# A change to a kernel

A Trainium2 kernel in raw Bass. Each change is traced through the code before it is run; then its result is given, and at the end why.

## The inputs

From the reference program:

~~~python
kernel_name = 'mk_decoder_postln_d1_seqx_r4_54f300'
~~~

The reference program's inputs, by name, type and shape:

~~~text
x: float32 [1, 2048, 256]
ctx_1024: float32 [1, 1601, 256]
L0_attn_wq: float32 [256, 256]
L0_attn_bq: float32 [256]
L0_attn_wk: float32 [256, 256]
L0_attn_bk: float32 [256]
L0_attn_wv: float32 [256, 256]
L0_attn_bv: float32 [256]
L0_attn_wo: float32 [256, 256]
L0_attn_bo: float32 [256]
L0_xattn_learnable_matrix: float32 [256, 256]
L0_ffn_shared_w1: float32 [1024, 256]
L0_ffn_shared_w2: float32 [256, 1024]
L0_ffn_experts_w1: float32 [8, 1024, 256]
L0_ffn_experts_w2: float32 [8, 256, 1024]
L0_ffn_gate_w: float32 [8, 256]
~~~

## The kernel

This version passes the check below. Parts that the changes do not touch are left out, as marked.

~~~python
import numpy as np
import concourse.bass as bass
from concourse import mybir
from contextlib import ExitStack
S = 2048
D = 256
H = 16
DH = D // H
CTX = 1601
HID = 1024
NE = 8
P = 128
DC = D // P
NT = S // P
QB = 512
NQ = S // QB
TPQ = QB // P
# ... lines 18 to 21 left out
NX = NE + 1
WE = 2 * DC * HID
WU = NX * WE // H
TB = 2
TW = TB * P
MAX_TILES = 2 * S // TW + NE - 1
NSLOT = MAX_TILES * TW
ROW = D + 4
# ... lines 30 to 38 stand in the diff
PIECES = [(t, c, min(QB, (t + 1) * P - c)) for t in range(NT) for c in range(0, (t + 1) * P, QB)]
# ... lines 40 to 47 stand in the diff
    if not last:
        load = [[0, []] for _ in range(NQUAD - 2)]
        for n in sorted(range(NPIECE), key=lambda n: -PIECES[n][2]):
            least = min(load, key=lambda x: x[0])
            least[0] += PIECES[n][2] + 64
            least[1].append(n)
        for s, (_, mine) in enumerate(load):
            for k, n in enumerate(mine):
                quads[s][PLACES[len(mine)][k]].append(("piece", n))
        quads[NQUAD - 2][1].append(("max", 0))
    for half in range(2):
        quads[1 + half][1].insert(0, ("fold", half))
        quads[3 + half][1].insert(0, ("turn", half))
    return quads
RING = ring_order(False)
RING_OF_HEAD = [x for quad in RING for place in quad for x in place]
RING_OF_LAST = [x for quad in ring_order(True) for place in quad for x in place]
NENTRY = len(RING_OF_HEAD)
NFIRST = NRING
# ... lines 67 to 87 stand in the diff
def decoder_layer(nc, x, xT, ctx_n, ctxT, wq, wk, wv, wo, b_qk, bv, bo, lm, w_all, gT, out):
    f32, f16, bf16, u32 = mybir.dt.float32, mybir.dt.float16, mybir.dt.bfloat16, mybir.dt.uint32
    ALU = mybir.AluOpType
    ACT = mybir.ActivationFunctionType
    X = mybir.AxisListType.X
    q_split = nc.dram_tensor("q_split", (2, D, S), f16).ap()
    k_split = nc.dram_tensor("k_split", (2, D, S), f16).ap()
    w_split_d = nc.dram_tensor("w_split_d", (2, P, NX * WE), f16).ap()
    sorted_x = nc.dram_tensor("sorted_x", (NSLOT, ROW), f32).ap()
    by_token = nc.dram_tensor("by_token", (3 * S + NSLOT, D), f32).ap()
    whole = ExitStack()
    with whole:
        def keep(name, shape, dt):
            return whole.enter_context(nc.sbuf_tensor(name, shape, dt))
        rows = keep("rows", [P, NT, ROW], f32)
        res = rows[:, :, 0:D]
        mats = keep("mats", [P, 2 * DC * D], f32)
        wo_split = mats[:, 0:DC * D].bitcast(f16).rearrange("p (s c n) -> p s c n", s=2, c=DC)
        xm = mats[:, DC * D:].rearrange("p (c n) -> p c n", c=DC)
        gate_split = keep("gate_split", [P, 2, DC, NE], f16)
# ... lines 108 to 111 left out
        with ExitStack() as two:
            attn = two.enter_context(nc.sbuf_tensor("attn", [P, NT, DH + D], f32))
            with ExitStack() as three:
                bo_rows = three.enter_context(nc.sbuf_tensor("bo_rows", [P, D], f32))
# ... lines 116 to 127 stand in the diff
                w_scale = three.enter_context(nc.sbuf_tensor("w_scale", [P, 1], f32))
                no_token = three.enter_context(nc.sbuf_tensor("no_token", [P, 1, ROW], f32))
                stack_in = [three.enter_context(nc.semaphore(f"stack_in{n}")) for n in range(NSTACK)]
                max_in = three.enter_context(nc.semaphore("max_in"))
                project(nc, f32, f16, ALU, ACT, x, xT, ctx_n, ctxT, wq, wk, wv, wo, b_qk, bv, bo, lm, gT,
                        q_split, k_split, res, wo_split, xm, gate_split, bo_rows, ident32, eps_col,
                        attn, values, qstack, kstack, ident16, hide_keys, partial, X, neg_max, max_row,
                        hide_queries, zeros16, ones16, fold, w_scale, no_token, stack_in, max_in)
                attend(nc, f32, f16, bf16, ALU, ACT, X, q_split, k_split, w_all, w_split_d, res, bo_rows, ident32,
                       attn, values, qstack, kstack, ident16, hide_keys, partial, neg_max, max_row,
                       hide_queries, zeros16, ones16, fold, w_scale, no_token, sorted_x, stack_in, max_in)
            weights = two.enter_context(nc.sbuf_tensor("weights", [P, 2, NX * WE], f16))
            finish(nc, f32, f16, u32, ALU, ACT, X, rows, res, attn, mats, wo_split, xm, gate_split, ident32, eps_col, w_split_d,
                   weights, slot_of, column_of, sorted_x, by_token, out)
def project(nc, f32, f16, ALU, ACT, x, xT, ctx_n, ctxT, wq, wk, wv, wo, b_qk, bv, bo, lm, gT,
            q_split, k_split, res, wo_split, xm, gate_split, bo_rows, ident32, eps_col,
            attn, values, qstack, kstack, ident16, hide_keys, partial, X, neg_max, max_row,
            hide_queries, zeros16, ones16, fold, w_scale, no_token, stack_in, max_in):
    es = ExitStack()
    with es:
        def sb(name, shape, dt):
            return es.enter_context(nc.sbuf_tensor(name, shape, dt))
        def sem(name):
            return es.enter_context(nc.semaphore(name))
        xT_sb = sb("xT_sb", [P, DC, S], f32)
        x_split = sb("x_split", [P, 2, DC, S], f16)
        w_in = sb("w_in", [P, 4, DC, D], f32)
        w_split = sb("w_split", [P, 3, 2, DC, D], f16)
        g_in = sb("g_in", [P, DC, NE], f32)
        lm_sb = sb("lm_sb", [P, DC, D], f32)
        ctxT_sb = sb("ctxT_sb", [P, DC, CTX], f32)
# ... lines 159 to 164 stand in the diff
        qk16 = sb("qk16", [P, 4, 2, QB], f16)
        proj = [es.enter_context(nc.psum_tensor(f"proj{i}", [P, QB], f32)) for i in range(2)]
        vps = [es.enter_context(nc.psum_tensor(f"vps{i}", [P, D], f32)) for i in range(2)]
        tps = [es.enter_context(nc.psum_tensor(f"tps{i}", [P, D], f32)) for i in range(2)]
        mps = es.enter_context(nc.psum_tensor("mps", [P, DC, D], f32))
        xT_in = [sem(f"xT_in{q}") for q in range(NQ)]
        qk_w_in, vo_w_in, small_in, ctx_in, res_in = sem("qk_w_in"), sem("vo_w_in"), sem("small_in"), sem("ctx_in"), sem("res_in")
        piece_ready, piece_done = sem("piece_ready"), sem("piece_done")
# ... lines 173 to 179 stand in the diff
        bias_scaled = sem("bias_scaled")
        v_ready, v_done = sem("v_ready"), sem("v_done")
        t_ready, t_done, m_ready, m_copied = sem("t_ready"), sem("t_done"), sem("m_ready"), sem("m_copied")
        OTHERS = 4 * (NQ - 1) + 1
        block = es.enter_context(nc.Block())
        @block.sync
        def _(sp):
            for n, w in enumerate((wq, wk)):
                sp.dma_start(w_in[:, n], w.rearrange("(c p) n -> p c n", p=P)).then_inc(qk_w_in, 16)
            for q in range(NQ):
                cols = slice(q * QB, (q + 1) * QB)
                sp.dma_start(xT_sb[:, :, cols], xT[:, cols].rearrange("(c p) n -> p c n", p=P)).then_inc(xT_in[q], 16)
            for n, w in enumerate((wv, wo)):
                sp.dma_start(w_in[:, 2 + n], w.rearrange("(c p) n -> p c n", p=P)).then_inc(vo_w_in, 16)
            for q in range(NQ):
                for n in range(4):
                    sp.wait_ge(qk_lo, 4 * q + n + 1)
                    what, c = n // 2, n % 2
                    for half in range(2):
                        sp.dma_start((q_split, k_split)[what][half, c * P:(c + 1) * P, q * QB:(q + 1) * QB],
                                     qk16[:, n, half, :]).then_inc(qk_stored[n], 16)
# ... lines 201 to 206 left out
            load_stack(sp, qstack, kstack, q_split, k_split, 0, 0, stack_in[0])
            sp.dma_start(ctx_sb[:, 0:CT - 1, :], ctx_n[0:(CT - 1) * P, :].rearrange("(t p) d -> p t d", p=P)).then_inc(ctx_in, 16)
            sp.dma_start(ctx_sb[0:CLAST, CT - 1, :], ctx_n[(CT - 1) * P:CTX, :]).then_inc(ctx_in, 16)
            sp.dma_start(res, x.rearrange("(t p) d -> p t d", p=P)).then_inc(res_in, 16)
# ... lines 211 to 217 stand in the diff
            nc.scalar.dma_start(b_cols[:], b_qk).then_inc(small_in, 16)
            nc.scalar.dma_start(g_in[:], gT.rearrange("(c p) n -> p c n", p=P)).then_inc(small_in, 16)
            nc.scalar.dma_start(bo_rows[:], bo.partition_broadcast(P)).then_inc(small_in, 16)
# ... lines 221 to 223 left out
            def first_half_x(q):
                cols = slice(q * QB, (q + 1) * QB)
# ... lines 226 to 231 left out
            for g in range(4 * NQ):
# ... lines 233 to 243 left out
                nc.scalar.activation(qk32[:, g % 2], proj[g % 2][:], ACT.Identity,
                                     bias=bq_scaled[:, c:c + 1] if what == 0 else b_cols[:, 1, c:c + 1],
                                     scale=DH ** -0.5 if what == 0 else 1.0).then_inc(qk_copied, 1)
            for t in range(CT):
                n = P if t < CT - 1 else CLAST
                act.wait_ge(t_ready, t + 1)
# ... lines 250 to 275 stand in the diff
            nc.gpsimd.memset(w_scale[:], WSCALE).then_inc(pool_done, 1)
            nc.gpsimd.memset(fold[:], 0.0).then_inc(fold_set, 1)
            for r in range(P // VW):
                pool.wait_ge(fold_set, 1 + r)
                nc.gpsimd.affine_select(out=fold[:], in_=fold[:], compare_op=ALU.not_equal, fill=1.0,
                                        base=-VW * r, pattern=[[-1, VW]], channel_multiplier=1).then_inc(fold_set, 1)
# ... lines 282 to 292 stand in the diff
                dve.wait_ge(hi_done, n)
                nc.vector.tensor_tensor(lo, whole_, hi, ALU.subtract).then_inc(split_done, 1)
            def second_half_x(q):
                cols = slice(q * QB, (q + 1) * QB)
# ... lines 297 to 313 left out
            def take_piece(n):
                dve.wait_ge(piece_ready, n + 1)
                reduce_piece(nc, X, ALU, proj[n % 2], partial, n).then_inc(piece_done, 1)
            for t in range(NT):
                dve.wait_ge(v_ready, t + 1)
                nc.vector.tensor_tensor(values[:, :, t, 0:DH], vps[t % 2][:].rearrange("p (h d) -> p h d", d=DH),
                                        bv_rows[:].rearrange("p (h d) -> p h d", d=DH), ALU.add).then_inc(v_done, 1)
# ... lines 321 to 327 left out
            nc.vector.tensor_copy(max_row[:], proj[NPIECE % 2][0:NT, 0:P]).then_inc(first_max_row, 1)
# ... lines 329 to 331 left out
        def _(pe):
            products = [(0, 0), (0, 1), (1, 0)]
            for g in range(4 * NQ):
# ... lines 335 to 339 left out
                for k in range(DC):
                    for a, b in products:
                        mm = nc.tensor.matmul(proj[g % 2][:], w_split[:, what, a, k, c * P:(c + 1) * P],
                                              x_split[:, b, k, q * QB:(q + 1) * QB], start=(n == 0), stop=(n == 5))
                        n += 1
                mm.then_inc(qk_ready, 1)
            pe.wait_ge(split_done, 2 + NQ)
            early = 0
            def next_piece():
                nonlocal early
                if early < NPIECE:
# ... lines 351 to 362 stand in the diff
                    pe.wait_ge(v_done, t - 1)
                n = 0
                for k in range(DC):
                    for a, b in products:
                        mm = nc.tensor.matmul(vps[t % 2][:], x_split[:, a, k, t * P:(t + 1) * P],
                                              w_split[:, 2, b, k], start=(n == 0), stop=(n == 5))
                        n += 1
                mm.then_inc(v_ready, 1)
# ... lines 371 to 373 left out
            for t in range(CT):
# ... lines 375 to 377 left out
                for k in range(DC):
                    mm = nc.tensor.matmul(tps[t % 2][0:n], ctxT_sb[:, k, t * P:t * P + n], lm_sb[:, k],
                                          start=(k == 0), stop=(k == DC - 1))
                mm.then_inc(t_ready, 1)
                next_piece()
            assert early + DC * CT - 2 > NPIECE
            for c in range(DC):
                for t in range(CT):
                    n = P if t < CT - 1 else CLAST
                    pe.wait_ge(t_done, t + 1)
                    mm = nc.tensor.matmul(mps[:, c], t_act[0:n, t, c * P:(c + 1) * P], ctx_sb[0:n, t],
                                          start=(t == 0), stop=(t == CT - 1))
                    if early < NPIECE:
                        next_piece()
                    elif c == DC - 1 and t == CT - 2:
                        pe.wait_ge(first_max_found, 1)
                        nc.tensor.transpose(proj[NPIECE % 2][0:NT, 0:P], neg_max[:], ident32[:]).then_inc(first_max_turned, 1)
            mm.then_inc(m_ready, 1)
def attend(nc, f32, f16, bf16, ALU, ACT, X, q_split, k_split, w_all, w_split_d, res, bo_rows, ident32, attn, values,
           qstack, kstack, ident16, hide_keys, partial, neg_max, max_row, hide_queries, zeros16, ones16, fold, w_scale,
           no_token, sorted_x, stack_in, max_in):
    es = ExitStack()
    with es:
        def sb(name, shape, dt):
            return es.enter_context(nc.sbuf_tensor(name, shape, dt))
        def sem(name):
            return es.enter_context(nc.semaphore(name))
        probs = sb("probs", [P, 2, TPQ * QB], f32)
        v_head = sb("v_head", [P, 2, NT, VW], f32)
        acc_sb = sb("acc_sb", [P, 2, NQ, QB], f32)
        folded = sb("folded", [P, QB], f32)
        inv = sb("inv", [P, 2, 2, NQ, 1], f32)
        w_in = sb("a_w_in", [P, 2, WU], f32)
        w_out = sb("a_w_out", [P, 2, 2, WU], f16)
        scores = [es.enter_context(nc.psum_tensor(f"scores{i}", [P, 2 * QB], f32)) for i in range(2)]
        ring = [es.enter_context(nc.psum_tensor(f"ring{i}", [P, QB], f32)) for i in range(NRING)]
        acc = es.enter_context(nc.psum_tensor("acc", [P, QB], f32))
        const_done = sem("const_done")
        scores_ready, exp_done = sem("scores_ready"), sem("exp_done")
        ring_ready, ring_done = sem("ring_ready"), sem("ring_done")
        max_found = sem("max_found")
        v_ready, pv_done, acc_copied = sem("v_ready"), sem("pv_done"), sem("acc_copied")
        inv_ready = sem("inv_ready")
        w_loaded = [sem(f"w_loaded{n}") for n in range(2)]
# ... lines 422 to 437 stand in the diff
                address_first(sp, h * WU * 2)
                sp.wait_ge(w_lo, h + 1)
                sp.dma_start(w_split_d[:, :, bass.ds(h * WU, WU)].rearrange("a p w -> p a w"),
# ... lines 441 to 445 left out
            def turn(i, last):
                for j in range(NSTACK):
                    if not (last and j == NSTACK - 1):
# ... lines 449 to 455 stand in the diff
                        load_weights(i + (j + 2), j % 2)
            with sp.Fori(0, H // NSTACK - 1) as k:
                turn(k * NSTACK, False)
            turn(H - NSTACK, True)
# ... lines 460 to 463 left out
        def _(pool):
            nc.gpsimd.memset(v_head[:, 1], 1.0).then_inc(const_done, 1)
            nc.gpsimd.memset(acc_sb[:, 1, 0:NQ - 1], 1.0).then_inc(const_done, 1)
            def copy_values(h, n, slot, first):
                if not first:
                    pool.wait_ge(pv_done, n * NQUAD - (NQUAD - 2))
                nc.gpsimd.tensor_copy(v_head[:, slot], values[:, bass.ds(h, 1)].rearrange("p o t v -> p (o t) v")).then_inc(v_ready, 1)
# ... lines 471 to 480 left out
            for g in range(NQ):
                tiles = slice(g * TPQ, (g + 1) * TPQ)
                nc.gpsimd.tensor_tensor(res[:, tiles], res[:, tiles],
# ... lines 484 to 491 left out
        def _(act):
            for half in range(2):
                for j in range(2):
                    at = (2 * half + j) * QB
                    fill = nc.scalar.activation(probs[:, 1, at:at + QB], ones16[:], ACT.Copy)
                fill.then_inc(exp_done, 1)
            def copy_acc(parity, qb, quads):
                act.wait_ge(pv_done, quads)
                nc.scalar.activation(acc_sb[:, parity, qb], acc[:], ACT.Copy).then_inc(acc_copied, 1)
            def head(i, j, last):
# ... lines 502 to 513 stand in the diff
                        if s == LAST_QUAD[b] + 1:
                            if b == 0:
                                act.wait_ge(inv_ready, h * 2 + 2)
                            copy_acc(j % 2, b, h * NQUAD + (LAST_QUAD[b] + 3))
            turns(act, head)
            copy_acc((H - 1) % 2, NQ - 1, H * NQUAD + 2)
        @block.tensor
        def _(pe):
            pe.wait_ge(const_done, 2)
            def fold_half(bank, parity, half):
                cols = slice(half * QB // 2, (half + 1) * QB // 2)
                for b in range(NQ):
                    mm = nc.tensor.matmul(bank[VW * b:VW * (b + 1), 0:QB // 2], fold[:], acc_sb[:, parity, b, cols],
                                          start=True, stop=True)
                return mm
            def turn_half(bank, half):
                for t in range(TPQ // 2):
                    at = half * QB // 2 + t * P
                    mm = nc.tensor.transpose(bank[:, t * P:(t + 1) * P], folded[:, at:at + P], ident32[:])
                return mm
            def turn_max(bank):
                return nc.tensor.transpose(bank[0:NT, 0:P], neg_max[:], ident32[:])
            nc.tensor.matmul(acc[:], zeros16[:], ones16[:], start=True, stop=False).then_inc(pv_done, 1)
            for bank in ring:
                mm = nc.tensor.matmul(bank[:], zeros16[:], ones16[:], start=True, stop=True)
            mm.then_inc(ring_ready, NRING)
# ... lines 540 to 558 stand in the diff
                first, last = k0 == 0, s == LAST_QUAD[qb]
                if first:
                    pe.wait_ge(acc_copied, h * NQ + (qb + 1))
# ... lines 562 to 589 stand in the diff
                        elif kind == "fold":
                            pe.wait_ge(acc_copied, h * NQ + 1)
                            mm = fold_half(bank, (j + 1) % 2, n)
                        else:
                            pe.wait_ge(ring_done, entries_before(h, "fold", n, last))
                            mm = turn_half(bank, n)
                        mm.then_inc(ring_ready, 1)
# ... lines 597 to 604 stand in the diff
                    else:
                        weigh(h, j % 2, s - 1, h * (2 * NQUAD) + (2 * s + 2))
                    through_ring(order[s][2])
            turns(pe, head)
            weigh(None, (H - 1) % 2, NQUAD - 1, H * 2 * NQUAD + 2)
            pe.wait_ge(acc_copied, H * NQ + 1)
            for k in range(4):
                kind, half, bank = k // 2, k % 2, ring[(NENTRIES - 4 + k) % NRING]
                pe.wait_ge(ring_done, NENTRIES - 4 + k - NRING + 1)
                if kind == 0:
                    fold_half(bank, (H - 1) % 2, half).then_inc(ring_ready, 1)
                else:
                    pe.wait_ge(ring_done, NENTRIES - 4 + half + 1)
                    turn_half(bank, half).then_inc(ring_ready, 1)
        @block.vector
        def _(dve):
# ... lines 621 to 623 left out
            def copy_max(bank):
                nc.vector.tensor_copy(max_row[:], bank[0:NT, 0:P]).then_inc(ring_done, 1)
            def copy_folded(bank, half):
                nc.vector.tensor_copy(folded[:, half * QB // 2:(half + 1) * QB // 2], bank[:, 0:QB // 2]).then_inc(ring_done, 1)
            def norm_half(bank, col, n, half):
                turned = bank[:, 0:TPQ // 2 * P].rearrange("p (t b v) -> p t b v", t=TPQ // 2, b=NQ)
                tiles = attn[:].rearrange("p (b t) d -> p t b d", t=TPQ)[:, half * TPQ // 2:(half + 1) * TPQ // 2]
                nc.vector.reciprocal(inv[:, half], turned[:, :, :, DH:DH + 1]).then_inc(inv_ready, 1)
                dve.wait_ge(inv_ready, n + 4)
                nc.vector.tensor_tensor(tiles[:, :, :, bass.ds(col, DH)], turned[:, :, :, 0:DH],
                                        inv[:, half].broadcast_to([P, TPQ // 2, NQ, DH]), ALU.mult).then_inc(ring_done, 1)
# ... lines 635 to 638 left out
            def head(i, j, last):
                h = i + j
                order = RING_OF_LAST if last else RING_OF_HEAD
                for entry, (kind, n) in enumerate(order):
                    bank = ring[(NFIRST + entry) % NRING]
                    if kind == "max":
                        dve.wait_ge(ring_done, h * NENTRY + (NFIRST + entry))
                        find_max()
                    dve.wait_ge(ring_ready, h * NENTRY + (NFIRST + entry + 1))
# ... lines 648 to 654 stand in the diff
                    else:
                        norm_half(bank, h * DH, h * 2 + (n + 1), n)
                dve.wait_ge(w_hi, h + 1)
# ... lines 658 to 660 left out
            for k in range(4):
                kind, half, bank = k // 2, k % 2, ring[(NENTRIES - 4 + k) % NRING]
                dve.wait_ge(ring_ready, NENTRIES - 4 + k + 1)
                if kind == 0:
                    copy_folded(bank, half)
                else:
                    norm_half(bank, H * DH, H * 2 + half + 1, half)
# ... lines 668 to 670 left out
def turns(engine, head):
    with engine.Fori(0, H // NSTACK - 1) as k:
        for j in range(NSTACK):
            head(k * NSTACK, j, False)
    for j in range(NSTACK):
        head(H - NSTACK, j, j == NSTACK - 1)
def finish(nc, f32, f16, u32, ALU, ACT, X, rows, res, attn, mats, wo_split, xm, gate_split, ident32, eps_col, w_split_d,
           weights, slot_of, column_of, sorted_x, by_token, out):
    es = ExitStack()
    with es:
        def sb(name, shape, dt):
            return es.enter_context(nc.sbuf_tensor(name, shape, dt))
        def sem(name):
            return es.enter_context(nc.semaphore(name))
        HEAD = 6
        R0, R1 = HEAD, HEAD + MAX_TILES
        NALL = S // TW + MAX_TILES
        HB = QB // TW
        NB = HC // HB
        NG = 4
        NC = S // TW
        HELD = TPQ // TB
# ... lines 693 to 698 left out
        work = sb("work", [P, 2 * 2 * DC * QB], f32)
        yT32 = work[:, 0:2 * DC * QB].rearrange("p (i c n) -> p i c n", i=2, c=DC)
        yT = [yT32[:, i].rearrange("p c n -> p (c n)").bitcast(f16).rearrange("p (s c n) -> p s c n", s=2, c=DC)
              for i in range(2)]
        summed = work[:, 2 * DC * QB:].rearrange("p (i t d) -> p i t d", i=2, t=TPQ)
# ... lines 704 to 709 left out
        def region(first, *shape):
            names = "abcd"[:len(shape)]
            return heads[:, first:first + int(np.prod(shape))].rearrange(
# ... lines 713 to 715 left out
        XR, YR = 2 * NG * TB * D // 2, 2 * NG * TB * D // 2 + 2 * TB * ROW
        x_rows = region(XR, 2, TB, ROW)
        y_rows = region(YR, 2, TB, D)
        at = HELD * TB * D
        logits = region(at, NT, NE)
        key = region(at + NT * NE, NT, NE)
        hot = region(at + 2 * NT * NE, 2, NT, NE)
        picked = region(at + 4 * NT * NE, NT, NE)
        scan = [region(at + 5 * NT * NE + i * (PADT + NT) * NE, PADT + NT, NE) for i in range(2)]
        at = YR
        rest = region(at, NT, NE)
        above = region(at, NE, NT)
        place = region(at + NT * NE, NT, NE)
        chosen = region(at + 2 * NT * NE, 2, NT, NE)
        best = sb("best", [P, 2, NT, 1], f32)
        first = sb("first", [P, NT, 1], f32)
# ... lines 732 to 734 left out
        before = sb("before", [P, P], f32)
# ... lines 736 to 750 left out
        xT = mats[:].bitcast(f16).rearrange("p (i s c n) -> p i s c n", i=2, s=2, c=DC)
# ... lines 752 to 758 left out
        tps = [es.enter_context(nc.psum_tensor(f"turned{i}", [P, DC, QB], f32)) for i in range(2)]
        ops = [es.enter_context(nc.psum_tensor(f"ops{i}", [P, TPQ, D], f32)) for i in range(2)]
# ... lines 761 to 792 left out
        def in_turn(engine, step, first, last, ahead=0):
# ... lines 794 to 804 left out
        def _(sp):
# ... lines 806 to 811 left out
            def load(n, parity):
                sp.dma_start(x_rows[:, parity],
                             sorted_x[bass.ds((n - R0) * TW, TW), :].rearrange("(t p) d -> p t d", p=P)).then_inc(rows_in[parity], 16)
# ... lines 815 to 833 left out
            def save(g):
                tiles = slice(g * TPQ, (g + 1) * TPQ)
                sp.dma_start(out[g * QB:(g + 1) * QB, :].rearrange("(t p) d -> p t d", p=P), res[:, tiles]).then_inc(stored, 16)
# ... lines 837 to 846 left out
        def _(pool):
# ... lines 848 to 856 left out
            for dst in (*scan, *tscan):
                nc.gpsimd.memset(dst[:] if dst in tscan else dst, 0.0).then_inc(consts_ready, 1)
# ... lines 859 to 866 left out
            for t in range(NT):
                for r in range(2):
                    nc.gpsimd.indirect_dma_start(
                        out=sorted_x, out_offset=bass.IndirectOffsetOnAxis(ap=slot_of[:, r, t:t + 1], axis=0),
                        in_=rows[:, t], in_offset=None).then_inc(scattered[t // TPQ], 16)
# ... lines 872 to 886 left out
        def _(act):
# ... lines 888 to 937 left out
            nc.scalar.activation(gap_exp[:], gap[:], ACT.Exp).then_inc(gap_exp_done, 1)
# ... lines 939 to 943 left out
            def last_norm(t, signal):
                nc.scalar.activation(res[:, t], res[:, t], ACT.Identity, bias=f_shift[:, t:t + 1],
                                     scale=f_rstd[:, t:t + 1]).then_inc(signal, 1)
# ... lines 947 to 955 left out
        def _(pe):
# ... lines 957 to 961 left out
            def turn_item(n):
# ... lines 963 to 967 left out
                for c in range(DC):
                    for t in range(TPQ):
                        tile = g * TPQ + t
                        src = attn[:, tile, DH + c * P:DH + (c + 1) * P] if step == 0 else res[:, tile, c * P:(c + 1) * P]
                        mm = nc.tensor.transpose(tps[n % 2][:, c, t * P:(t + 1) * P], src, ident32[:])
                mm.then_inc(turned, 1)
            def multiply(n):
# ... lines 975 to 980 left out
                for t in range(TPQ):
                    if step == 1:
                        for k in range(DC):
                            mm = nc.tensor.matmul(ops[n % 2][:, t], yT32[:, n % 2, k, t * P:(t + 1) * P], w[:, k],
# ... lines 985 to 987 left out
                    for k in range(DC):
                        for a, b in products:
                            mm = nc.tensor.matmul(ops[n % 2][:, t, 0:width], yT[n % 2][:, a, k, t * P:(t + 1) * P],
                                                  w[:, b, k], start=(m == 0), stop=(m == 5))
                            m += 1
                mm.then_inc(product, 1)
# ... lines 994 to 1004 left out
            def turn(n, parity):
# ... lines 1006 to 1010 left out
                for c in range(DC):
                    cols = slice(c * P, (c + 1) * P)
                    for i in range(TB):
                        mm = nc.tensor.transpose(f_tps[parity][:, c, i * P:(i + 1) * P],
                                                 x_rows[:, parity, i, cols] if t is None else res[:, t * TB + i, cols], ident32[:])
                mm.then_inc(f_turned, 1)
# ... lines 1017 to 1020 left out
            def widen(n, parity):
                at = column(n)
                pe.wait_ge(x_lo, n + 1)
                for b in range(NB):
                    if not isinstance(n, int) or n >= 1:
                        pe.wait_ge(silu_done, n * NB + (b + 1 - NB))
                    for j in range(HB):
                        m = 0
                        for k in range(DC):
                            for a, c in products:
                                mm = nc.tensor.matmul(hps[b][:, j * TW:(j + 1) * TW],
# ... lines 1032 to 1034 left out
                    mm.then_inc(h_ready, 1)
            def narrow(n, parity):
                at = column(n)
                if not isinstance(n, int) or n >= 2:
                    pe.wait_ge(y_done, n - 1)
                for i in range(TB):
                    m = 0
                    for j in range(HC):
                        if i == 0 and j % HB == 0:
                            pe.wait_ge(hid_lo, n * NB + (j // HB + 1))
                        for a, c in products:
                            mm = nc.tensor.matmul(yps[parity][:, i], hid[:, parity, a, j, i * P:(i + 1) * P],
# ... lines 1047 to 1049 left out
                mm.then_inc(y_ready, 1)
# ... lines 1051 to 1069 left out
        def _(dve):
# ... lines 1071 to 1115 left out
            def count_tiles():
                nc.vector.tensor_copy(scan[0][:, PADT:], picked).then_inc(count_step, 1)
                for k in range(4):
                    src, dst = scan[k % 2], scan[(k + 1) % 2]
# ... lines 1120 to 1122 left out
            def place_tokens():
# ... lines 1124 to 1128 left out
                for k in range(3):
                    src, dst = tscan[k % 2], tscan[(k + 1) % 2]
# ... lines 1131 to 1144 left out
                nc.vector.tensor_copy(rows[:, :, BEST_SLOT], slot32[:, 0]).then_inc(slots_ready, 1)
            def find_gap():
                nc.vector.tensor_tensor(gap[:], best[:, 1], best[:, 0], ALU.subtract).then_inc(gap_found, 1)
            def find_columns():
                end_tile = tscan[1][:, PADE:].rearrange("p (o e) -> p o e", o=1)
                nc.vector.tensor_tensor(past[:], tile_no[:].broadcast_to([P, MAX_TILES, NE]),
                                        end_tile.broadcast_to([P, MAX_TILES, NE]), ALU.is_ge).then_inc(columns_step, 1)
# ... lines 1152 to 1155 left out
            def find_gates():
# ... lines 1157 to 1159 left out
                nc.vector.reciprocal(rows[:, :, GATE:GATE + 1], den[:]).then_inc(gates_step, 1)
                dve.wait_ge(gates_step, 2)
                nc.vector.tensor_tensor(den[:], rows[:, :, GATE:GATE + 1], gap_exp[:], ALU.mult).then_inc(gates_step, 1)
# ... lines 1163 to 1187 left out
            def find_rows(n, parity):
# ... lines 1189 to 1191 left out
                nc.vector.tensor_tensor(second[:, parity], x_rows[:, parity, :, BEST_SLOT],
                                        own_slot[:, bass.ds(n - R0, 1)].rearrange("p o t -> p (o t)"),
                                        ALU.not_equal).then_inc(found_step, 1)
# ... lines 1195 to 1198 left out
                nc.vector.scalar_tensor_tensor(out=behind[:, parity], in0=goal[:, parity], scalar=2.0 * S,
                                               in1=own_slot[:, bass.ds(n - R0, 1)].rearrange("p o t -> p (o t)"),
                                               op0=ALU.is_ge, op1=ALU.mult).then_inc(found_step, 1)
# ... lines 1202 to 1208 left out
            def take(n, parity):
# ... lines 1210 to 1216 left out
                tiles = slice(t * TB, (t + 1) * TB)
                if t < HELD:
                    nc.vector.tensor_scalar(held[:, tiles], yps[parity], 1.0 / WSCALE, None, ALU.mult).then_inc(y_done, 1)
# ... lines 1220 to 1229 left out
            def combine(c):
                tiles = slice(c * TB, (c + 1) * TB)
# ... lines 1232 to 1236 left out
                nc.vector.tensor_tensor(res[:, tiles], res[:, tiles], returned[:, c % NG, 0], ALU.add).then_inc(combined, 1)
# ... lines 1238 to 1243 left out
            def last_scale(part, first_tile, last_tile):
                tiles = slice(first_tile, last_tile)
                dve.wait_ge(f_sd_done, part)
                nc.vector.reciprocal(f_rstd[:, tiles], f_sd[:, tiles]).then_inc(f_rstd_done, 1)
                dve.wait_ge(f_rstd_done, part)
                nc.vector.scalar_tensor_tensor(out=f_shift[:, tiles], in0=f_mean_var[:, tiles, 0], scalar=-1.0,
                                               in1=f_rstd[:, tiles], op0=ALU.mult, op1=ALU.mult).then_inc(f_shift_done, 1)
# ... lines 1251 to 1291 left out
def kernel(**inputs):
# ... lines 1293 to 1296 left out
    def lay_out(w1, w2):
        first = w1.reshape(NX, HID, DC, P).transpose(3, 0, 2, 1).reshape(P, NX, WE // 2)
# ... lines 1299 to 1321 left out
~~~

## The check

Each version is built for the chip and then run in the instruction-level simulator with its race detector on. The run must end, and the outputs must be finite and agree with the reference within bounds. A version can fail by a data race, a semaphore race, a deadlock, NaN or inf, wrong values, a read of memory that it has not written, or a refusal by the build. The simulator fills memory that was never written with NaN and refuses most reads of bytes that still belong to an earlier tile.

## Change 1, to the kernel above

~~~diff
--- before.py
+++ after.py
@@ -30,9 +30,12 @@
 BEST_SLOT, TOKEN, GATE, GATE_DIFF = range(D, ROW)
 NEG = -1.0e30
 WSCALE = 256.0
-SLOTS = 4
-MROW = 96
-ZROW = SLOTS * DH
+Q_HALF, K_HALF = (0, 0, 1), (0, 1, 0)
+SLOTS = len(Q_HALF)
+GROUP = P // 2
+MROW = SLOTS * DH
+MAX_ROWS = (MROW, GROUP + MROW)
+MAX_DMAS = 16 * len(MAX_ROWS)
 NSTACK = 4
 QUADS = [(qb, 4 * k) for qb in range(NQ) for k in range(qb + 1)]
 NQUAD = len(QUADS)
@@ -40,8 +43,10 @@
 NPIECE = len(PIECES)
 VW = 32
 LAST_QUAD = [max(s for s, (b, _) in enumerate(QUADS) if b == qb) for qb in range(NQ)]
-STACK_DMAS = 16 * 2 * SLOTS
+STACK_DMAS = 16 * 2 * 2 * SLOTS
 NRING = 3
+SCORE_TILES = ((0, 1), (2, 3))
+DIAGONAL_TILES = ((0, 3), (1, 2))
 PLACES = {4: (0, 1, 1, 2), 5: (0, 1, 1, 2, 2)}
 def ring_order(last):
     quads = [[[], [], []] for _ in range(NQUAD)]
@@ -67,21 +72,32 @@
 VFIRST = NT - 5
 NENTRIES = NFIRST + (H - 1) * NENTRY + len(RING_OF_LAST) + 4
 assert NENTRY % NRING == 0
-def form_piece(nc, bank, qstack, kstack, ident16, hide_keys, slot, n):
+def group_rows(group, rows):
+    return slice(group * GROUP, group * GROUP + rows)
+def hide_half(group, part):
+    return 0 if group == part else 1
+def form_piece(nc, bank, qstack, kstack, ident16, hide_keys, slot, n, group):
     t, c, w = PIECES[n]
     diagonal = c + w == (t + 1) * P
-    mm = nc.tensor.matmul(bank[:, 0:w], qstack[0:MROW, slot, t * P:(t + 1) * P],
-                          kstack[0:MROW, slot, c:c + w], start=True, stop=not diagonal)
+    rows = group_rows(group, MROW)
+    mm = nc.tensor.matmul(bank[:, 0:w], qstack[rows, slot, t * P:(t + 1) * P],
+                          kstack[rows, slot, c:c + w], start=True, stop=not diagonal)
     if diagonal:
-        mm = nc.tensor.matmul(bank[:, w - P:w], ident16[:], hide_keys[:], start=False, stop=True)
+        rows = group_rows(group, GROUP)
+        for part, (a, b) in enumerate(((0, P), (GROUP, P))):
+            copy = hide_half(group, part)
+            mm = nc.tensor.matmul(bank[:, w - P + a:w - P + b], ident16[rows, copy], hide_keys[rows, copy, a:b],
+                                  start=False, stop=part == 1)
     return mm
 def reduce_piece(nc, X, ALU, bank, partial, n):
     t, c, w = PIECES[n]
     return nc.vector.tensor_reduce(out=partial[:, t, c // QB:c // QB + 1], in_=bank[:, 0:w], axis=X, op=ALU.max)
 def load_stack(sp, qstack, kstack, q_split, k_split, h, slot, signal):
-    for s in range(SLOTS):
-        for dst, src, half in ((qstack, q_split, s // 2), (kstack, k_split, s % 2)):
-            sp.dma_start(dst[s * DH:(s + 1) * DH, slot, :], src[half, bass.ds(h * DH, DH), :]).then_inc(signal, 16)
+    for group in range(2):
+        for s in range(SLOTS):
+            at = group * GROUP + s * DH
+            for dst, src, half in ((qstack, q_split, Q_HALF[s]), (kstack, k_split, K_HALF[s])):
+                sp.dma_start(dst[at:at + DH, slot, :], src[half, bass.ds(h * DH, DH), :]).then_inc(signal, 16)
 def entries_before(h, kind, n, last):
     order = RING_OF_LAST if last else RING_OF_HEAD
     return h * NENTRY + (NFIRST + order.index((kind, n)) + 1)
@@ -116,12 +132,12 @@
                 values = three.enter_context(nc.sbuf_tensor("values", [P, H, NT, VW], f32))
                 qstack = three.enter_context(nc.sbuf_tensor("qstack", [P, NSTACK, S], f16))
                 kstack = three.enter_context(nc.sbuf_tensor("kstack", [P, NSTACK, S], f16))
-                ident16 = three.enter_context(nc.sbuf_tensor("ident16", [P, P], bf16))
-                hide_keys = three.enter_context(nc.sbuf_tensor("hide_keys", [P, P], bf16))
+                ident16 = three.enter_context(nc.sbuf_tensor("ident16", [P, 2, P], bf16))
+                hide_keys = three.enter_context(nc.sbuf_tensor("hide_keys", [P, 2, P], bf16))
                 partial = three.enter_context(nc.sbuf_tensor("partial", [P, NT, NQ], f32))
                 neg_max = three.enter_context(nc.sbuf_tensor("neg_max", [P, NT], f32))
                 max_row = three.enter_context(nc.sbuf_tensor("max_row", [NT, P], f16))
-                hide_queries = three.enter_context(nc.sbuf_tensor("hide_queries", [P, P], bf16))
+                hide_queries = three.enter_context(nc.sbuf_tensor("hide_queries", [P, 2, P], bf16))
                 zeros16 = three.enter_context(nc.sbuf_tensor("zeros16", [P, P], bf16))
                 ones16 = three.enter_context(nc.sbuf_tensor("ones16", [P, QB], bf16))
                 fold = three.enter_context(nc.sbuf_tensor("fold", [P, VW], f32))
@@ -159,6 +175,7 @@
         ctx_sb = sb("ctx_sb", [P, CT, D], f32)
         t_act = sb("t_act", [P, CT, D], f32)
         b_cols = sb("b_cols", [P, 2, DC], f32)
+        ones_row = sb("ones_row", [P, NSTACK * S // P], f16)
         bq_scaled = sb("bq_scaled", [P, DC], f32)
         bv_rows = sb("bv_rows", [P, D], f32)
         qk32 = sb("qk32", [P, 2, QB], f32)
@@ -173,7 +190,7 @@
         first_max_found, first_max_turned, first_max_row = sem("first_max_found"), sem("first_max_turned"), sem("first_max_row")
         fold_set = sem("fold_set")
         rows_zeroed = sem("rows_zeroed")
-        pool_zeroed, pool_done, stacks_set = sem("pool_zeroed"), sem("pool_done"), sem("stacks_set")
+        pool_zeroed, pool_done, stacks_set, swapped = sem("pool_zeroed"), sem("pool_done"), sem("stacks_set"), sem("swapped")
         hi_done, split_done = sem("hi_done"), sem("split_done")
         qk_ready, qk_copied, qk_hi, qk_lo = sem("qk_ready"), sem("qk_copied"), sem("qk_hi"), sem("qk_lo")
         qk_stored = [sem(f"qk_stored{n}") for n in range(4)]
@@ -211,7 +228,8 @@
             for h in range(1, NSTACK):
                 load_stack(sp, qstack, kstack, q_split, k_split, h, h, stack_in[h])
             sp.wait_ge(first_max_row, 1)
-            sp.dma_start(qstack[MROW:MROW + 1, 0, :], max_row[:, :]).then_inc(max_in, 16)
+            for row in MAX_ROWS:
+                sp.dma_start(qstack[row:row + 1, 0, :], max_row[:, :]).then_inc(max_in, 16)
             sp.wait_ge(res_in, 16)
         @block.scalar
         def _(act):
@@ -250,26 +268,35 @@
                 nc.scalar.activation(t_act[0:n, t], tps[t % 2][0:n], ACT.Gelu).then_inc(t_done, 1)
         @block.gpsimd
         def _(pool):
+            def swap_halves(matrix):
+                for to in range(2):
+                    nc.gpsimd.dma_start(matrix[to * GROUP:(to + 1) * GROUP, 1, :],
+                                        matrix[(1 - to) * GROUP:(2 - to) * GROUP, 0, :]).then_inc(swapped, 16)
             nc.gpsimd.memset(no_token[:], 0.0).then_inc(rows_zeroed, 1)
             pool.wait_ge(rows_zeroed, 1)
             nc.gpsimd.memset(no_token[:, :, TOKEN:TOKEN + 1], 2.0 * S).then_inc(rows_zeroed, 1)
             nc.gpsimd.memset(ident32[:], 0.0).then_inc(pool_zeroed, 1)
             nc.gpsimd.memset(eps_col[:], EPS).then_inc(pool_done, 1)
             nc.gpsimd.memset(values[:, :, :, DH:VW], 0.0).then_inc(pool_zeroed, 1)
-            nc.gpsimd.memset(ident16[:], 0.0).then_inc(pool_zeroed, 1)
-            nc.gpsimd.memset(hide_keys[:], 0.0).then_inc(pool_zeroed, 1)
-            nc.gpsimd.memset(hide_queries[:], 0.0).then_inc(pool_zeroed, 1)
+            nc.gpsimd.memset(ident16[:, 0], 0.0).then_inc(pool_zeroed, 1)
+            nc.gpsimd.memset(hide_keys[:, 0], 0.0).then_inc(pool_zeroed, 1)
+            nc.gpsimd.memset(hide_queries[:, 0], 0.0).then_inc(pool_zeroed, 1)
+            nc.gpsimd.memset(ones_row[:], 1.0).then_inc(pool_zeroed, 1)
             nc.gpsimd.memset(partial[:], NEG * 10.0).then_inc(pool_done, 1)
-            pool.wait_ge(pool_zeroed, 5)
-            nc.gpsimd.affine_select(out=ident16[:], in_=ident16[:], compare_op=ALU.not_equal, fill=1.0,
+            pool.wait_ge(pool_zeroed, 6)
+            for row in MAX_ROWS:
+                nc.gpsimd.dma_start(kstack[row:row + 1, :, :].rearrange("o n s -> o (n s)"), ones_row[:]).then_inc(stacks_set, 16)
+            nc.gpsimd.affine_select(out=ident16[:, 0], in_=ident16[:, 0], compare_op=ALU.not_equal, fill=1.0,
                                     base=0, pattern=[[-1, P]], channel_multiplier=1).then_inc(pool_done, 1)
-            nc.gpsimd.affine_select(out=hide_keys[:], in_=hide_keys[:], compare_op=ALU.is_ge, fill=NEG,
+            nc.gpsimd.affine_select(out=hide_keys[:, 0], in_=hide_keys[:, 0], compare_op=ALU.is_ge, fill=NEG,
                                     base=0, pattern=[[-1, P]], channel_multiplier=1).then_inc(pool_done, 1)
             nc.gpsimd.affine_select(out=ident32[:], in_=ident32[:], compare_op=ALU.not_equal, fill=1.0,
                                     base=0, pattern=[[-1, P]], channel_multiplier=1).then_inc(pool_done, 1)
             nc.gpsimd.memset(values[:, :, :, DH:DH + 1], 1.0).then_inc(pool_done, 1)
             pool.wait_ge(pool_done, 6)
-            nc.gpsimd.affine_select(out=hide_queries[:], in_=hide_queries[:], compare_op=ALU.is_ge, fill=NEG,
+            for matrix in (ident16, hide_keys):
+                swap_halves(matrix)
+            nc.gpsimd.affine_select(out=hide_queries[:, 0], in_=hide_queries[:, 0], compare_op=ALU.is_ge, fill=NEG,
                                     base=0, pattern=[[1, P]], channel_multiplier=-1).then_inc(pool_done, 1)
             nc.gpsimd.memset(zeros16[:], 0.0).then_inc(pool_done, 1)
             nc.gpsimd.memset(ones16[:], 1.0).then_inc(pool_done, 1)
@@ -282,11 +309,9 @@
             pool.wait_ge(fold_set, 1 + P // VW)
             pool.wait_ge(pool_done, 10)
             pool.wait_ge(rows_zeroed, 2)
-            nc.gpsimd.memset(kstack[ZROW:P], 0.0).then_inc(stacks_set, 1)
-            nc.gpsimd.memset(qstack[ZROW:P], 0.0).then_inc(stacks_set, 1)
-            pool.wait_ge(stacks_set, 2)
-            nc.gpsimd.memset(kstack[MROW:MROW + 1], 1.0).then_inc(stacks_set, 1)
-            pool.wait_ge(stacks_set, 3)
+            swap_halves(hide_queries)
+            pool.wait_ge(swapped, 16 * 2 * 3)
+            pool.wait_ge(stacks_set, 16 * len(MAX_ROWS))
         @block.vector
         def _(dve):
             def second_half(lo, hi, whole_, n):
@@ -351,12 +376,12 @@
                     if early == 0:
                         pe.wait_ge(stack_in[0], STACK_DMAS)
                         pe.wait_ge(pool_done, 6)
-                        pe.wait_ge(stacks_set, 3)
+                        pe.wait_ge(swapped, 16 * 2 * 2)
                     if early < 2:
                         pe.wait_ge(qk_copied, 4 * NQ)
                     else:
                         pe.wait_ge(piece_done, early - 1)
-                    form_piece(nc, proj[early % 2], qstack, kstack, ident16, hide_keys, 0, early).then_inc(piece_ready, 1)
+                    form_piece(nc, proj[early % 2], qstack, kstack, ident16, hide_keys, 0, early, early % 2).then_inc(piece_ready, 1)
                     early += 1
             for t in range(NT):
                 if t >= 2:
@@ -422,16 +447,24 @@
         w_stored = [sem(f"w_stored{n}") for n in range(2)]
         rows_stored = sem("rows_stored")
         w_hi, w_lo, biased = sem("w_hi"), sem("w_lo"), sem("biased")
-        half_width = []
-        for qb, k0 in QUADS:
-            w = [QB - P * j if k0 == qb * TPQ else QB for j in range(TPQ)]
-            half_width.append((w[0:2], w[2:4]))
+        def halves_of(s):
+            qb, k0 = QUADS[s]
+            if k0 != qb * TPQ:
+                return [[(j, j % 2 * QB, QB) for j in half] for half in SCORE_TILES]
+            return [[(j, QB - (QB - P * j) if (j, n) == (1, 0) else n * QB, QB - P * j) for n, j in enumerate(half)]
+                    for half in DIAGONAL_TILES]
+        def span(s, half):
+            tiles = halves_of(s)[half]
+            first = tiles[0][1]
+            assert first + tiles[0][2] == tiles[1][1]
+            return first, tiles[0][2] + tiles[1][2]
         block = es.enter_context(nc.Block())
         @block.sync
         def _(sp):
             def load_max(slot, n):
                 sp.wait_ge(ring_done, n)
-                sp.dma_start(qstack[MROW:MROW + 1, slot, :], max_row[:, :]).then_inc(max_in, 16)
+                for row in MAX_ROWS:
+                    sp.dma_start(qstack[row:row + 1, slot, :], max_row[:, :]).then_inc(max_in, 16)
             def load_weights(h, parity):
                 sp.dma_start(w_in[:, parity], w_all[:, bass.ds(h * WU, WU)]).then_inc(w_loaded[parity], 16)
             def store_weights(h, parity):
@@ -449,7 +482,7 @@
                         load_max((j + 1) % NSTACK, entries_before(i + j, "max", 0, False))
                     if not last:
                         address_first(sp, (i + (j + NSTACK)) * DH * S * 2)
-                        sp.wait_ge(scores_ready, i * (2 * NQUAD) + 2 * NQUAD * (j + 1))
+                        sp.wait_ge(scores_ready, i * (4 * NQUAD) + 4 * NQUAD * (j + 1))
                         load_stack(sp, qstack, kstack, q_split, k_split, i + (j + NSTACK), j, stack_in[j])
                     store_weights(i + j, j % 2)
                     if not (last and j >= NSTACK - 2):
@@ -502,12 +535,13 @@
                 h = i + j
                 for s, (qb, k0) in enumerate(QUADS):
                     for half in range(2):
-                        w = sum(half_width[s][half])
-                        act.wait_ge(scores_ready, h * (2 * NQUAD) + (2 * s + half + 1))
+                        first, w = span(s, half)
+                        act.wait_ge(scores_ready, h * (4 * NQUAD) + 2 * (2 * s + half + 1))
                         if half == 0:
                             act.wait_ge(pv_done, h * NQUAD + (s + 1))
-                        nc.scalar.activation(probs[:, s % 2, half * 2 * QB:half * 2 * QB + w],
-                                             scores[half][:, 0:w], ACT.Exp).then_inc(exp_done, 1)
+                        at = half * 2 * QB + first
+                        nc.scalar.activation(probs[:, s % 2, at:at + w],
+                                             scores[half][:, first:first + w], ACT.Exp).then_inc(exp_done, 1)
                     if s == 0:
                         copy_acc((j + 1) % 2, NQ - 1, h * NQUAD + 2)
                     for b in range(NQ - 1):
@@ -540,19 +574,23 @@
             def scores_half(h, slot, s, half):
                 qb, k0 = QUADS[s]
                 pe.wait_ge(exp_done, h * (2 * NQUAD) + (2 * s + half + 1))
-                at = 0
-                for j in (2 * half, 2 * half + 1):
-                    w = half_width[s][half][j % 2]
+                diagonal = k0 == qb * TPQ
+                for group, (j, at, w) in enumerate(halves_of(s)[half]):
                     kt = k0 + j
-                    diagonal = k0 == qb * TPQ
-                    mm = nc.tensor.matmul(scores[half][:, at:at + w], kstack[0:MROW + 1, slot, kt * P:(kt + 1) * P],
-                                          qstack[0:MROW + 1, slot, (qb + 1) * QB - w:(qb + 1) * QB],
+                    used = group_rows(group, MROW + 1)
+                    mm = nc.tensor.matmul(scores[half][:, at:at + w], kstack[used, slot, kt * P:(kt + 1) * P],
+                                          qstack[used, slot, (qb + 1) * QB - w:(qb + 1) * QB],
                                           start=True, stop=not diagonal)
-                    if diagonal:
-                        mm = nc.tensor.matmul(scores[half][:, at:at + P], ident16[:], hide_queries[:],
-                                              start=False, stop=True)
-                    at += w
-                mm.then_inc(scores_ready, 1)
+                    if not diagonal:
+                        mm.then_inc(scores_ready, 1)
+                if diagonal:
+                    for part, b in enumerate((GROUP, P)):
+                        for group, (j, at, w) in enumerate(halves_of(s)[half]):
+                            copy, used = hide_half(group, part), group_rows(group, GROUP)
+                            mm = nc.tensor.matmul(scores[half][:, at:at + b], ident16[used, copy],
+                                                  hide_queries[used, copy, 0:b], start=False, stop=part == 1)
+                            if part == 1:
+                                mm.then_inc(scores_ready, 1)
             def weigh(h, slot, s, exps):
                 qb, k0 = QUADS[s]
                 pe.wait_ge(exp_done, exps)
@@ -562,28 +600,29 @@
                     pe.wait_ge(v_ready, h + 1)
                 if qb == 0:
                     nc.tensor.matmul(acc[:], zeros16[:], ones16[:], start=True, stop=False)
-                for j in range(TPQ):
-                    w = half_width[s][j // 2][j % 2]
-                    at = j // 2 * 2 * QB + (0 if j % 2 == 0 else half_width[s][j // 2][0])
+                for j, at, w in sorted((j, half * 2 * QB + at, w) for half in range(2) for j, at, w in halves_of(s)[half]):
                     mm = nc.tensor.matmul(acc[VW * j:VW * (j + 1), QB - w:QB], v_head[:, slot, k0 + j],
                                           probs[:, s % 2, at:at + w], start=first and qb > 0, stop=last)
                 mm.then_inc(pv_done, 1)
             def head(i, j, last):
                 h = i + j
                 slot, next_slot = j, (j + 1) % NSTACK
-                pe.wait_ge(max_in, h * 16 + 16)
+                pe.wait_ge(max_in, h * MAX_DMAS + MAX_DMAS)
                 if not last:
                     pe.wait_ge(stack_in[next_slot], (i // NSTACK + 1 + (j + 1) // NSTACK) * STACK_DMAS
                                if isinstance(i, int) else i * (STACK_DMAS // NSTACK) + (1 + (j + 1) // NSTACK) * STACK_DMAS)
                 order = ring_order(last)
                 entry = 0
+                given = [0, 0]
                 def through_ring(items):
-                    nonlocal entry
+                    nonlocal entry, given
                     for kind, n in items:
                         bank = ring[(NFIRST + entry) % NRING]
                         pe.wait_ge(ring_done, h * NENTRY + (NFIRST + entry - NRING + 1))
                         if kind == "piece":
-                            mm = form_piece(nc, bank, qstack, kstack, ident16, hide_keys, next_slot, n)
+                            group = given.index(min(given))
+                            given[group] += PIECES[n][2]
+                            mm = form_piece(nc, bank, qstack, kstack, ident16, hide_keys, next_slot, n, group)
                         elif kind == "max":
                             pe.wait_ge(max_found, h + 1)
                             mm = turn_max(bank)
@@ -597,8 +636,10 @@
                         entry += 1
                 for s in range(NQUAD):
                     scores_half(h, slot, s, 0)
+                    given = [w for _, _, w in halves_of(s)[0]]
                     through_ring(order[s][0])
                     scores_half(h, slot, s, 1)
+                    given = [w for _, _, w in halves_of(s)[1]]
                     through_ring(order[s][1])
                     if s == 0:
                         weigh(None, (j + 1) % 2, NQUAD - 1, h * (2 * NQUAD) + 2)
@@ -648,7 +689,7 @@
                     if kind == "piece":
                         reduce_piece(nc, X, ALU, bank, partial, n).then_inc(ring_done, 1)
                     elif kind == "max":
-                        dve.wait_ge(max_in, h * 16 + 16)
+                        dve.wait_ge(max_in, h * MAX_DMAS + MAX_DMAS)
                         copy_max(bank)
                     elif kind == "fold":
                         copy_folded(bank, n)
~~~

### Trace

1. Hunks in order.
- Constants: `SLOTS` 3, `GROUP` 64, `MROW` 48, `MAX_ROWS` (48, 112), `MAX_DMAS` 32, `STACK_DMAS` 192; tile pairings `SCORE_TILES` and `DIAGONAL_TILES`.
- `form_piece` takes a row group; its mask becomes two K=64 matmuls. `load_stack` issues 12 DMAs.
- `ident16`, `hide_keys`, `hide_queries` become [P, 2, P]; `ones_row` [P, 64] f16 and semaphore `swapped` are new.
- Two max-row DMAs per head, in `project` and in `load_max`.
- Pool: `swap_halves`, ones rows by DMA on `stacks_set`, `pool_zeroed` wait 6; the stack memsets go.
- PE early pieces wait `swapped` 64 in place of `stacks_set` 3.
- `attend`: `halves_of`, `span`, `scores_ready` at 4 per quad, exp spans, `weigh` offsets, `given` balancing, `max_in` at 32 per head.

2. Are all contracted rows written? `at = group * GROUP + s * DH` gives rows 0..47 and 64..111. Pieces read `group_rows(group, MROW)`, exactly those. Scores read 49 rows, adding 48 and 112: qstack gets them from the max DMAs, kstack from `ones_row`. Rows 49..63 and 113..127 are never read, so dropping the zero memsets costs nothing. Slot products are hi·hi, hi·lo and lo·hi; the lo·lo term dropped is tiny, and the projections' `products` list omits it too.

3. Ones rows: the destination is [1, 8192], the source 128×64 = 8192 elements. The memset precedes it through `pool.wait_ge(pool_zeroed, 6)`; the six increments are ident32, values, ident16, hide_keys, hide_queries and ones_row. Early pieces do not touch kstack rows 48 and 112; the end-of-block `pool.wait_ge(stacks_set, 32)` covers both DMAs before `attend`. The load_stack rows are disjoint from them.

4. Masks. Copy 1 holds the opposite half: partitions 0..63 have original rows 64..127, and the reverse. Group 0, part 0 uses copy 0, rows 0..63; group 1, part 0 uses copy 1, also original rows 0..63. Part 1 selects original rows 64..127 in both. `hide_keys` row q is NEG for k > q, so part 0 needs columns 0..127 and part 1 columns 64..127, as `((0, P), (GROUP, P))` says. `hide_queries` row k is NEG for q < k, so part 0 needs 0..63 and part 1 0..127, as `(GROUP, P)` says. Values agree.

5. Could two row tiles hit one PSUM bank? The Trainium skill's PSUM page warns that TensorE writes from different row tiles into one bank and quadrant collide. Off the diagonal, group 0 writes columns 0..511 and group 1 writes 512..1023: separate banks. On it, half 0 has j=0 at 0..511 and j=3 at 512..639; half 1 has j=1 at 128..511 and j=2 at 512..767. Each group keeps its bank, mask matmuls included. Spans are (0, 640) and (128, 640), and the assertion holds. A ring bank is reused only after `pe.wait_ge(ring_done, ...)`, so a change of group there follows completion. `proj[early % 2]` always has group `early % 2`.

6. Exp and weigh. For s=0, half 1, ACT writes probs 1024+128 .. 1024+768. Weigh reads j=1 at 1152 with width 384, j=2 at 1536 with width 256, j=3 at 512 with width 128, j=0 at 0 with width 512. All lie inside the written spans, and the query columns `QB - w:QB` match.

7. `scores_ready`: each half increments twice, once per group. At h=0, s=0, half 0, ACT waits 2; half 1 waits 4; the last quad's half 1 waits 2·20 = 40 = 4·NQUAD. A middle head, h=5, starts at 200 and its first wait is 202. SP waits `i*40 + 40*(j+1)` before reloading slot j, which agrees.

8. `stack_in`: the first wait is 192; for i=4, j=0 it is 4·48 + 192 = 384; for i=12 it is 4·192. `max_in`: `project` gives 32; head h waits 32h + 32 on PE and on DVE before `copy_max`, and head h's `load_max` follows that copy. The next pair of DMAs is therefore issued only after the previous pair was seen complete. The sum closes, unmixed.

9. `swapped`: is each of its waits tied to particular DMAs? Pool issues, after `pool.wait_ge(pool_done, 6)`, two DMAs for ident16 and two for hide_keys, each +16: 64 in all. PE then has `pe.wait_ge(swapped, 16 * 2 * 2)`, meant for those four. Pool goes on with the affine_select of hide_queries, memsets of zeros16, ones16 and w_scale, the fold selects, then waits fold_set 5, pool_done 10 and rows_zeroed 2, and runs `swap_halves(hide_queries)`: two more DMAs on the same semaphore, up to 96.

10. What orders the third swap after the first two, or after PE's wait? The Pool waits in between name only Pool's own compute semaphores. The first Pool wait on `swapped` is the one for 96, after the third swap was issued. Nothing from PE feeds back to Pool here. Same-queue issue is no help: the Trainium skill's DMA page says two DMAs through the same engine are not ordered, and that with two in flight on one semaphore a threshold can be filled by the later one's early increments. Concretely, 48 from three landed DMAs, 8 from a lagging hide_keys swap and 8 from a hide_queries swap make 64. PE would pass with part of `hide_keys[:, 1]` unlanded.

11. Does another PE wait cover it? `stack_in[0]` and `pool_done` 6 say nothing of the swap DMAs; `pool_done` 6 is met before they are issued. PE's first diagonal piece, t=0, reads `ident16[rows, 1]` and `hide_keys[rows, 1]` directly after. In practice the swaps probably land long before the projections end, so values would likely be right; the threshold is ambiguous all the same.

12. Remaining places. Operands start at partition 0 or 64 with K of 48, 49 or 64, in agreement on both sides, legal row positions. `given` is a list in the scope of `head`, rebound before each ring call. The SBUF total cannot be formed from the printed lines; the growth is 128 B + 768 B per partition.

13. Weighing: values, banks and the counts of `scores_ready`, `stack_in` and `max_in` hold. The fault is `swapped`: a wait for 64 beneath six unordered DMA increments of 16, four of which it means. A detector that asks which increments can meet a wait should report it in the first block, before outputs matter. The remaining doubt is whether same-queue DMAs count as ordered to it. Forecast: a semaphore race on `swapped`.

Verdict before the run: it fails with a semaphore race (chance of passing: 30 in 100).

### Result

The version failed with a semaphore race.

~~~text
SemaphoreRace: PE (I-752) waits for semaphore $124 swapped >= 64, which can be met by Pool (I-292) (incremented it to 16), Pool (I-293) (incremented it to 32), Pool (I-294) (incremented it to 48), Pool (I-295) (incremented it to 64) and also by Pool (I-294) (incremented it to 48), Pool (I-295) (incremented it to 64), Pool (I-322) (incremented it to 80), Pool (I-323) (incremented it to 96): on hardware the wait may pass after either.
~~~

## Trying a fix

Steps 9 and 10 found this. I-292 to I-295 are the four swaps that PE's wait for 64 means; I-322 and I-323 are `swap_halves(hide_queries)`. Pool must see 64 on `swapped` before issuing that third swap; PE's wait can then stay.

~~~diff
--- before.py
+++ after.py
@@ -310,4 +310,5 @@
             pool.wait_ge(pool_done, 10)
             pool.wait_ge(rows_zeroed, 2)
+            pool.wait_ge(swapped, 16 * 2 * 2)
             swap_halves(hide_queries)
             pool.wait_ge(swapped, 16 * 2 * 3)
~~~

Both late increments now come after all four that PE's wait counts, so 64 has one meaning. Pool waits only on swaps it has already issued, so no cycle arises, and the total stays 96. `stacks_set` and `max_in` have no such overlap. The remaining risk is a second fault hidden by the first, in the attention loop's row groups or counts; those recount correctly. Chance of passing: 85 in 100.

The patched version passed the check.

The run confirms that the race on `swapped` is gone and that no second fault shows in the check; the patched version was not run on a chip. The patch cures the fault and keeps all of the change. It gives up one overlap: the `hide_queries` swaps can no longer be in flight beside the first four. A semaphore of their own for those two swaps would likely serve as well, but was not run.

## Why change 1 failed

A wait for a count is sound when any increment it does not mean comes after the wait, or after the increments that it does mean. The Trainium skill's DMA page supplies the rest: DMAs on one queue do not complete in order, and a later one's early increments can fill an earlier one's count.

Before the change, each mask had one copy, written by Pool's compute instructions alone, and no DMA copied it, so PE's `pool_done` wait covered `ident16` and `hide_keys`. On a chip the first diagonal piece could read `ident16[rows, 1]` or `hide_keys[rows, 1]` before the data lands, so the hazard is real there; not run.

The trace in hindsight. The forecast of a semaphore race was right, and steps 9 and 10 decided it. Step 11 rightly found that `pool_done` 6 is met before the swaps are issued. One clause of step 12 is false: `given` is rebound before the first two ring calls of each quad, but not before `through_ring(order[s][2])`, which goes on with the counts left by the second; this only affects how pieces are shared between the groups. The message settles step 13's doubt: the increments of these DMAs on `swapped`, issued from the same Pool queue, do not count as ordered by the checker. The patched version's pass also supports the closings on probs spans, `scores_ready`, `stack_in` and `max_in`, within the simulator. Step 12 left the SBUF total unformed; the build accepted it.

To carry over. When a change puts several DMA batches on one semaphore, compare each wait with the total that can be in flight: a wait for the earlier batch's whole count is sound if the later batch is issued after that wait, or after the earlier batch has been waited for.
